# A change to a kernel

A Trainium2 kernel in Tile. Each change is traced through the code before it is run; then its result is given, and at the end why.

## The inputs

From the reference program:

~~~python
kernel_name = 'mk_gnn_resnorm_d1_gnn_r8_608c05'
~~~

The reference program's inputs, by name, type and shape:

~~~text
x: float32 [6250, 256]
src: int32 [200000]
dst: int32 [200000]
L0_gnn_W_gc: float32 [256, 256]
L0_gnn_b_gc: float32 [256]
L0_gnn_W_res: float32 [256, 256]
L0_gnn_b_res: float32 [256]
L0_gnn_Wg: float32 [256, 64]
L0_gnn_bg: float32 [64]
L0_gnn_w1: float32 [64, 256, 512]
L0_gnn_b1: float32 [64, 512]
L0_gnn_w2: float32 [64, 512, 256]
L0_gnn_b2: float32 [64, 256]
L0_gnn_gamma: float32 [256]
L0_gnn_beta: float32 [256]
~~~

## The kernel

This version passes the check below. Parts that the changes do not touch are left out, as marked.

~~~python
from contextlib import ExitStack
import concourse.bass as bass
import concourse.tile as tile
from concourse import mybir
from concourse.bass import ds
from concourse.masks import make_identity
from concourse._compat import with_exitstack
F32 = mybir.dt.float32
F32R = mybir.dt.float32r
BF16 = mybir.dt.bfloat16
FP16 = mybir.dt.float16
I32 = mybir.dt.int32
# ... lines 13 to 16 left out
PSUM = bass.MemoryType.PSUM
DRAM = bass.MemoryType.DRAM
DVE_E = mybir.EngineType.DVE
SP_E = mybir.EngineType.SP
PE_E = mybir.EngineType.PE
ACT_E = mybir.EngineType.Activation
N = 6250
TP = 125
NT = N // TP
D = 256
# ... lines 27 to 34 left out
WIN = 128
# ... lines 36 to 44 left out
SIZES = ((2, 416), (5, 384), (7, 320), (12, 288), (22, 256), (31, 224), (40, 192), (46, 160), (64, 128))
FIRST = max(s for r, s in SIZES)
MOST = -(-FIRST // 128)
HAVE = [max(r for r, s in SIZES if s > 128 * k) for k in range(1, MOST)]
ENDS = [r + sum(min(r, h) for h in HAVE) for r in HAVE]
COLS = E + sum(HAVE)
# ... lines 51 to 55 left out
def _place(r):
    return r + sum(min(r, h) for h in HAVE), 1 + sum(r < h for h in HAVE), next(s for a, s in SIZES if r < a)
# ... lines 58 to 60 left out
def _plan():
# ... lines 62 to 72 left out
    while 16.0 + 1.03 * (pe + (NGU - g) * 0.265) < (NGU - g) * 1.77:
# ... lines 74 to 88 left out
        dense.append((g, k, w, n))
# ... lines 90 to 92 left out
    while g < NGU:
# ... lines 94 to 96 left out
        gather.append((g, k))
# ... lines 98 to 112 left out
def gnn_moe_kernel(ctx, tc, x_in, src, dst, bases, nexts, firsts, parts, lasts, W_gc, b_gc, W_res, b_res, Wg, bg, w1, b1, w2, b2,
                   gamma, beta, out):
    nc = tc.nc
    V, S, G, T = nc.vector, nc.scalar, nc.gpsimd, nc.tensor
    def floor_div(o, v, by):
        V.tensor_scalar(o, v, 1.0 / by, 0.5 / by - 0.5, op0=ALU.mult, op1=ALU.add)
        V.tensor_scalar(o, o, MAGIC, MAGIC, op0=ALU.add, op1=ALU.subtract)
# ... lines 120 to 131 left out
    dram = ctx.enter_context(tc.tile_pool(name="dram", bufs=1, space=DRAM))
# ... lines 133 to 137 left out
    y_dram = dram.tile([2 * N + 128 * COLS, D], F32, name="y_dram")
    const = ctx.enter_context(tc.tile_pool(name="const", bufs=1))
# ... lines 140 to 142 left out
    G.iota(iota_f, pattern=[[1, 128]], base=0, channel_multiplier=0,
           allow_small_or_imprecise_dtypes=True)
# ... lines 145 to 151 left out
    G.iota(pidx, pattern=[[0, 1]], base=0, channel_multiplier=1,
           allow_small_or_imprecise_dtypes=True)
# ... lines 154 to 158 left out
    with tc.tile_pool(name="edges", bufs=1) as ep, ExitStack() as later:
# ... lines 160 to 171 left out
        some = ep.tile([1, 1], I32, name="some")
# ... lines 173 to 185 left out
        with tc.tile_pool(name="late", bufs=1) as lp, tc.tile_pool(name="both", bufs=2) as bp, \
                tc.tile_pool(name="deg", bufs=1) as dp, tc.tile_pool(name="hot", bufs=2) as hp, \
                tc.tile_pool(name="ld", bufs=2) as ld, \
                tc.tile_pool(name="ps_deg", bufs=1, space=PSUM) as ps_deg, \
                tc.tile_pool(name="ps_a", bufs=2, space=PSUM) as ps_a:
# ... lines 191 to 219 left out
            for k, w in enumerate((W_gc, W_res)):
# ... lines 221 to 228 left out
            for c, (g0, k, w, n) in enumerate(DENSE):
                if c == ND - 1 or DENSE[c + 1][2] != w:
                    G.memset(wide[:, DENSE[a][0]:g0 + k * n], float(w - 1))
                    wides.append((DENSE[a][0], g0 + k * n, w))
# ... lines 233 to 244 left out
            for k, values in enumerate((LOW, HIGH)):
                c = 0
                while c < NC:
                    m = 1
                    while c + m < NC and values[c + m] == values[c]:
                        m += 1
                    G.memset(limits[:, k, c:c + m], float(values[c]))
# ... lines 252 to 309 left out
            def placed():
# ... lines 311 to 314 left out
                T.transpose(pp, clip, ident)
# ... lines 316 to 319 left out
            def turned(t):
                pt = ps_a.tile([128, 2, TP], F32, name="pt")
                for k in range(2):
                    T.transpose(pt[:, k, :], state[t - t % 2][:, t % 2, k * 128:(k + 1) * 128], ident[:TP, :TP])
# ... lines 324 to 326 left out
            def project(t):
                pr = ps_a.tile([TP, 2 * D], F32, name="pr")
                for k in range(2):
                    T.matmul(pr, state["fT", t][:, k, :], wcat[:, k, :], start=(k == 0), stop=(k == 1))
# ... lines 331 to 351 left out
            off = [(S.activation, (keyg[:, g0 - GD:g0 - GD + k], dstf[:, g0:g0 + k], AF.Identity),
                    neg[:, ND + c:ND + c + 1]) for c, (g0, k) in enumerate(GATHER)]
            YR = 2 * N // 128
            def zero_rows(r, n):
                nc.sync.dma_start(out=y_dram[0:128 * YR, :].rearrange("(p r) d -> p r d", p=128)[:, r:r + n, :],
                                  in_=zeros[:, None, :D].to_broadcast([128, n, D]))
            turned(0)
            for i in range(NGR // CG):
# ... lines 360 to 384 left out
                for c in range(CG):
                    r = c % 2
                    T.matmul(degp[64 * r:64 * r + 64, :], hot_row[:, c // 2, :, r],
# ... lines 388 to 392 left out
                if i == 48:
                    zero_rows(YR - 1, 1)
                    nc.sync.dma_start(out=y_dram[128 * YR:2 * N, :], in_=zeros[:2 * N - 128 * YR, :D])
# ... lines 396 to 413 left out
            for k in range(2):
                T.matmul(pd, fold[:, k, :], dsb[:, k::2], start=(k == 0), stop=(k == 1))
# ... lines 416 to 431 left out
            T.transpose(pdm, dmax.to_broadcast([TP, 128]), ident[:TP, :TP])
# ... lines 433 to 436 left out
        def add_to_nodes(res, idx):
            G.indirect_dma_start(out=z_dram[:, :], out_offset=bass.IndirectOffsetOnAxis(ap=idx, axis=0),
                                 in_=res, in_offset=None, compute_op=ALU.add)
        with tc.tile_pool(name="xs", bufs=1) as xs, tc.tile_pool(name="hotg", bufs=2) as hg, \
                tc.tile_pool(name="res", bufs=1) as rsp, tc.tile_pool(name="rows", bufs=1) as rp, \
                tc.tile_pool(name="hotc", bufs=2) as hc, tc.tile_pool(name="cnt", bufs=1) as cp, \
                tc.tile_pool(name="ps_c", bufs=4, space=PSUM) as ps_c, \
                tc.tile_pool(name="ps_s", bufs=1, space=PSUM) as ps_s, \
                tc.tile_pool(name="ps_g", bufs=2, space=PSUM) as ps_g:
            counts = [cp.tile([128, NT, WIN], F32R, name=f"counts{i}") for i in range(2)]
            for i, t0, clear in [(0, t0, c) for t0, c in zip(range(0, NT - 10, 10), (V, G, V, G))] + \
# ... lines 448 to 451 left out
            for i in range(NR):
# ... lines 453 to 455 left out
                ring.append(r)
            def fetch(r, idx):
                G.indirect_dma_start(out=f32(r[:, :2 * D]), out_offset=None, in_=h_dram[:, :],
                                     in_offset=bass.IndirectOffsetOnAxis(ap=idx, axis=0))
            def add_rows(pg, r, hot, first, last):
                T.matmul(pg, hot, r[:, D:], start=first, stop=False)
                T.matmul(pg[:, :D], hot, r[:, :D], start=False, stop=last)
            def rows_of(col, name):
                to = rsp.tile([WIN, WIN], F32, name=name)
                V.tensor_scalar(to, iota_f, shift[:, col:col + 1], None, op0=ALU.is_equal)
                return to
            def sums_done(res, c):
                row = nc.values_load(base_i[0:1, c:c + 1], engines=(SP_E,), min_val=0, max_val=N,
                                     skip_runtime_bounds_check_because="at most N")
# ... lines 470 to 482 left out
            def left_edges():
# ... lines 484 to 487 left out
                T.transpose(pn, nmis[:, 0:1], ident)
# ... lines 489 to 497 left out
            groups = [(c, j, i) for c, (g0, k, w, n) in enumerate(DENSE) for j in range(n) for i in range(k)]
# ... lines 499 to 509 left out
            def count(g):
# ... lines 511 to 516 left out
                T.matmul(pc, los[g // PAIRS][:, r // 2, :, r % 2], hots.pop(g), start=(i == 0),
                         stop=(i == k - 1))
                if i == k - 1:
                    if j % 8 == 0:
                        _, live["at"] = nc.values_load_multi_w_load_instructions(
                            places[c:c + 1, j:j + 8], engines=(ACT_E, DVE_E), min_val=0, max_val=WIN - w,
                            skip_runtime_bounds_check_because="clipped to what the window leaves")
                    carried(1)
                    at, pc = live["at"][j % 8], pc.rearrange("p (t w) -> p t w", w=w)
                    if j == 0:
                        live["adds"], live["carry"], live["puts"] = [], [], []
                    if c == 0 and j == 0:
                        live["puts"].append(S.copy(counts[0][:, :, :w], pc).ins)
                    else:
                        if j == 0:
                            step = nc.values_load(step_i[0:1, c:c + 1], engines=(DVE_E,), min_val=0, max_val=WIN - 1,
                                                  skip_runtime_bounds_check_because="clipped to the window")
                            put = S.copy(counts[c % 2][:, :, 1:w], pc[:, :, 1:])
                            to, had = counts[c % 2][:, :, 0:1], counts[(c - 1) % 2][:, :, ds(step, 1)]
                        else:
                            put = S.copy(counts[c % 2][:, :, 1:][:, :, ds(at, w - 1)], pc[:, :, 1:])
                            to = had = counts[c % 2][:, :, ds(at, 1)]
                        for a in live["adds"]:
                            tc.declare_no_dep(put.ins, a, reason="other columns of the window")
                        live["carry"].append((to, pc[:, :, 0:1], had, j))
                        live["puts"].append(put.ins)
# ... lines 543 to 547 left out
            def carried(but):
                while len(live["carry"]) > but:
                    to, more, had, j = live["carry"].pop(0)
                    add = V.tensor_tensor(to, more, f32(had), ALU.add).ins
                    tc.add_manual_dep(add, live["puts"][j].name, SYNCED, reason="its bank, and the column of the part in front")
                    for a in live["puts"][j + 1:]:
                        tc.declare_no_dep(add, a, reason="columns behind it")
                    live["adds"].append(add)
            def multiply(c, t):
                sm, by = banks[c % 2][:, :D + 2], counts[c % 2][:TP, t, :]
                T.matmul(sm, by, hrow[:, t, D:], start=(t == 0), stop=False)
                T.matmul(sm[:, :D], by, hrow[:, t, :D], start=False, stop=(t == NT - 1))
# ... lines 560 to 565 left out
            def last_rows():
                pw, res = banks[(ND - 1) % 2][:, :D + 2], ends_met["dense"]
                T.matmul(pw, rows_of(ND, "overd"), ends_met["gather"], start=True, stop=True)
# ... lines 569 to 591 left out
            def x_turn(bank, xr, n):
                for u in range(n):
                    for k in range(2):
                        T.transpose(bank[:, (2 * u + k) * TP:(2 * u + k + 1) * TP], xr[:, u, k * 128:(k + 1) * 128],
# ... lines 596 to 599 left out
            def x_logits(bank, xT, n):
                for u in range(n):
                    for k in range(2):
                        T.matmul(bank[:TP, u * E:(u + 1) * E], xT[:, (2 * u + k) * TP:(2 * u + k + 1) * TP],
                                 wgate[:, k, :], start=(k == 0), stop=(k == 1))
            def x_top(bank, n, to, toi):
# ... lines 606 to 617 left out
                def copied():
                    V.tensor_copy(to, best[:, :n, :2])
# ... lines 620 to 654 left out
            def dense():
# ... lines 656 to 659 left out
                made_of = 1
                for q in range(HOTS - 1):
                    hot_of(q)
                    if q % 3 == 2:
                        halves(made_of)
                        made_of += 2
                S.activation(counts[0][:, NT - 10:, :], iota_f[:, None, :].to_broadcast([128, 10, WIN]), AF.Copy, scale=0.0)
                g, n = 0, DENSE[0][1] * DENSE[0][3]
                for g in range(n):
                    yield of_one_hots(0) / n, lambda g=g: count(g)
                    if g % 4 == 3:
                        yield 1.0, lambda t=made_of: halves(t)
                        made_of += 2
                for c in range(ND):
# ... lines 674 to 680 left out
                    for t in range(NT):
                        for g in todo.get(t, []):
                            yield us, lambda g=g: count(g)
                        if c == 0 and t % 2 == 0 and made_of < NT:
                            yield 1.0, lambda t=made_of: halves(t)
                            made_of += 2
                            if made_of > NT:
# ... lines 688 to 694 left out
            rows = [(i, g) for i, (g0, k) in reversed(list(enumerate(GATHER))) for g in range(g0, g0 + k)]
# ... lines 696 to 708 left out
            def gather(n):
# ... lines 710 to 722 left out
                if g == g0 + k - 1:
                    if not top:
                        T.matmul(live["pg"], live["overg"], ends_met["gather"], start=False, stop=True)
# ... lines 726 to 747 left out
            ge = later.enter_context(tc.tile_pool(name="gen", bufs=1))
# ... lines 749 to 751 left out
            with tc.For_i(0, n_groups, 1) as gi:
# ... lines 753 to 768 left out
                for k in range(2):
                    T.transpose(pe[:, k, :], ends[:, k:k + 1].to_broadcast([128, 128]), ident)
# ... lines 771 to 783 left out
                with tc.For_i(0, n_win, 1):
                    at = ge.tile([128, 1], F32, name="at")
                    V.tensor_sub(at, ends[:, 0:1], start)
# ... lines 787 to 791 left out
                    V.tensor_scalar(hot, iota_f, at, None, op0=ALU.is_equal)
# ... lines 793 to 812 left out
    ones = ctx.enter_context(tc.tile_pool(name="onepool", bufs=1)).tile([128, 128], F32, name="ones")
    V.memset(ones, 1.0)
    b1T = ctx.enter_context(tc.tile_pool(name="b1pool", bufs=1)).tile([128, 4, E], F32, name="b1T")
    xpool = ctx.enter_context(tc.tile_pool(name="xpool", bufs=1))
    x = xpool.tile([TP, NT, D], F32, name="x")
    rpool = ctx.enter_context(tc.tile_pool(name="route", bufs=1))
    ids = rpool.tile([128, COLS], I32, name="ids")
    dest = rpool.tile([128, COLS], I32, name="dest")
# ... lines 821 to 832 left out
    rtp = tc.tile_pool(name="rt", bufs=1)
# ... lines 834 to 842 left out
    going = [rt.tile([TP, E, n], BF16, name=f"going{k}") for k, n in enumerate((NA, NB))]
    for g, n in zip(going, (NA, NB)):
# ... lines 845 to 851 left out
    G.iota(dump, pattern=[[128, COLS]], base=2 * N + 1, channel_multiplier=1,
           allow_small_or_imprecise_dtypes=True)
# ... lines 854 to 864 left out
    for k, (r, s) in enumerate(SIZES):
# ... lines 866 to 869 left out
    with tc.tile_pool(name="xw", bufs=1) as xw, tc.tile_pool(name="xl", bufs=3) as xl, \
            tc.tile_pool(name="xt", bufs=4) as xt, \
            tc.tile_pool(name="ps_x", bufs=3, space=PSUM) as ps_x:
# ... lines 873 to 876 left out
        pick = [[rt.tile([TP, E, n], BF16, name=f"pick{j}{k}") for j in range(2)] for k, n in enumerate((NA, NB))]
        both = [rt.tile([TP, E, n], BF16, name=f"both{k}") for k, n in enumerate((NA, NB))]
        incl = [rt.tile([TP, E, n], BF16, name=f"incl{k}") for k, n in enumerate((NA, NB))]
# ... lines 880 to 893 left out
        def turn(t):
            pt = ps_x.tile([128, 2, TP], F32, name="ptx")
            for k in range(2):
                T.transpose(pt[:, k, :], x[:, t, k * 128:(k + 1) * 128], ident[:TP, :TP])
            turned[t] = xt.tile([128, 2, TP], F32, name="xT")
            S.copy(turned[t], pt)
        def route(t):
            pl = turned["pl"]
            for k in range(2):
                T.matmul(pl[:, t - ta, :], turned[t][:, k, :], wgate[:, k, :], start=(k == 0), stop=(k == 1))
        p0 = ps_x.tile([TP, D], F32, name="p0", bufs=1)
        assert tb - ta <= 8
        turned["pl"] = ps_x.tile([TP, tb - ta, E], F32, name="pl")
        with tc.manual_schedule():
            sums = {}
            for t0 in range(ta, tb, 2):
                n = min(2, tb - t0)
                z = xl.tile([TP, 2, D + 2], F32, name="z")
                node_dma(nc.sync, True, z[:, :n, :], node_rows(z_dram, t0, n))
                node_dma(nc.sync, True, x[:, t0:t0 + n, :], node_rows(r_dram, t0, n))
                sums[t0] = z
            nc.sync.dma_start(out=b1row, in_=b1)
            for a, b, o in spans[:-1]:
                picked(a, b, o)
            chosen(0)
            for t0, z in sums.items():
                n = min(2, tb - t0)
                V.tensor_tensor(x[:, t0:t0 + n, :], x[:, t0:t0 + n, :], bsum[:, None, :].to_broadcast([TP, n, D]),
                                ALU.add)
                s_in = xl.tile([TP, 2], F32, name="s_in")
                V.tensor_scalar_max(s_in[:, :n], z[:, :n, D], 1.0)
                S.activation(s_in[:, :n], s_in[:, :n], AF.Sqrt)
                V.reciprocal(s_in[:, :n], s_in[:, :n])
                for t in range(t0, t0 + n):
                    V.scalar_tensor_tensor(x[:, t, :], z[:, t - t0, :D], s_in[:, t - t0:t - t0 + 1], x[:, t, :],
                                           op0=ALU.mult, op1=ALU.add)
                    turn(t)
                    if t > ta + 1:
                        route(t - 2)
            for t in range(max(ta, tb - 2), tb):
                route(t)
            scanned(0)
            logit = xt.tile([TP, tb - ta, E], F32, name="logit")
            V.tensor_tensor(logit, turned["pl"], bgate[:, None, :].to_broadcast([TP, tb - ta, E]), ALU.add)
            best = xt.tile([TP, tb - ta, 8], F32, name="best")
            besti = xt.tile([TP, tb - ta, 8], U32, name="besti")
            for t in range(ta, tb):
                V.max(out=best[:, t - ta, :], in_=logit[:, t - ta, :])
                V.max_index(out=besti[:, t - ta, :], in_max=best[:, t - ta, :], in_values=logit[:, t - ta, :])
            V.tensor_copy(top[:, ta:tb, :], best[:, :, :2])
            V.tensor_copy(topi[:, ta:tb, :], besti[:, :, :2])
            for t in range(ta, tb):
                T.matmul(p0, ones[:TP, :TP], x[:, t, :], start=(t == ta), stop=(t == tb - 1))
            S.activation(c0, p0, AF.Copy, scale=1.0 / ((tb - ta) * TP))
            node_dma(nc.sync, False, x[:, ta:tb, :], node_rows(x_dram, ta, tb - ta))
            for a, b in ((0, ta), (tb, NT)):
                for t0 in range(a, b, 10):
                    n = min(10, b - t0)
                    node_dma(nc.sync, True, x[:, t0:t0 + n, :], node_rows(x_dram, t0, n))
        for k in range(4):
            pb = ps_x.tile([128, E], F32, name="pb", tag="pl")
            T.transpose(pb, b1row[:, k * 128:(k + 1) * 128], ident[:E, :E])
            S.copy(b1T[:, k, :], pb)
    with tc.using_default_side("right"):
        wp = ctx.enter_context(tc.tile_pool(name="wt", bufs=3))
        gx = ctx.enter_context(tc.tile_pool(name="gx", bufs=8))
    w1v = w1.rearrange("e (k p) h -> e p k h", p=128)
    w2v = w2.rearrange("e (k p) d -> e p k d", p=128)
    as_written = []
    def in_order(ins):
        if not as_written:
            tc.keep_in_program_order(ins)
    def first_weights(at):
        er = nc.values_load(at, engines=(SP_E, DVE_E), min_val=0, max_val=E - 1,
                            skip_runtime_bounds_check_because="an expert")
        w1s = wp.tile([128, 2, H], F32, name="w1s")
        in_order(nc.sync.dma_start(out=w1s, in_=w1v[ds(er, 1)].rearrange("o p k h -> (o p) k h")))
        b1c = gx.tile([128, 4], F32, name="b1c", bufs=4)
        V.tensor_copy(b1c, b1T[:, :, ds(er, 1)].rearrange("p c o -> p (c o)"))
        return w1s, b1c
# ... lines 974 to 981 stand in the diff
    picked(*spans[-1])
    chosen(1)
    scanned(1)
    g2 = rt.tile([TP, NT], F32, name="g2")
    V.tensor_sub(g2, top[:, :, 1], top[:, :, 0])
    S.activation(g2, g2, AF.Exp)
    g1 = rt.tile([TP, NT], F32, name="g1")
    V.tensor_scalar(g1, g2, 1.0, None, op0=ALU.add)
    V.reciprocal(g1, g1)
    V.tensor_mul(gates[:, 1, :], g2, g1)
    V.tensor_copy(gates[:, 0, :], g1)
    both_r = rt.tile([TP, 2, NT], F32, name="both_r")
    EC = 10
    with tc.tile_pool(name="ps_r", bufs=1, space=PSUM) as ps_r, tc.manual_schedule(engines={PE_E}):
        cps = ps_r.tile([128, 3, E], F32, name="cps")
        for k, n in enumerate((NA, NB)):
            T.matmul(cps[:TP, 0, :], ones_b[:TP, :TP], incl[k][:, :, n - 1], start=(k == 0), stop=(k == 1))
        def ranks(k, e0, n):
            m = (NA, NB)[k]
            rk = ps_r.tile([TP, n, m], F32, name="rk", bufs=7, padded_shape=[TP, 512 // m, m])
            T.matmul(rk, upto_b[:TP, :TP], both[k][:, e0:e0 + n, :], start=True, stop=False)
            T.matmul(rk, ones_b[:TP, :TP], incl[k][:, e0:e0 + n, :], start=False, stop=False)
            if k:
                T.matmul(rk, ones_b[:TP, :TP], incl[0][:, e0:e0 + n, NA - 1:].to_broadcast([TP, n, m]), start=False,
                         stop=False)
            return rk, k, e0, n, m
        assert NA * EC <= 512 and NB * E <= 512
        parts = [(0, e0, min(EC, E - e0)) for e0 in range(0, E, EC)] + [(1, 0, E)]
        early = [ranks(*a) for a in parts[:3]]
        cnt = rt.tile([TP, E], F32, name="cnt")
        V.tensor_copy(cnt, cps[:TP, 0, :])
        scr = rt.tile([TP, E], F32, name="scr")
        own = rt.tile([E, 1], F32, name="own")
        V.scalar_tensor_tensor(scr[:E], cnt[:E], 1.0, ident[:E, :E], op0=ALU.mult, op1=ALU.mult, accum_out=own)
        more_of = rt.tile([E, 1], F32, name="more_of")
        V.scalar_tensor_tensor(scr[:E], cnt[:E], own, ones[:E, :E], op0=ALU.is_gt, op1=ALU.mult, accum_out=more_of)
        place = rt.tile([E, 1], F32, name="place")
        V.scalar_tensor_tensor(scr[:E], cnt[:E], own, lower, op0=ALU.is_equal, op1=ALU.mult, accum_out=place)
        V.tensor_add(place, place, more_of)
        first_b = rt.tile([E, 1], F32, name="first_b")
        for k, h in enumerate(HAVE):
            V.scalar_tensor_tensor(first_b, place, float(h), first_b if k else place, op0=ALU.min, op1=ALU.add)
        T.transpose(cps[:, 1, :], first_b.to_broadcast([E, 128]), ident[:E, :E])
        at_place = rt.tile([E, E], F32, name="at_place")
        V.tensor_scalar(at_place, iota_f[:E, :E], place, None, op0=ALU.is_equal)
        T.matmul(cps[:, 2, :], number, at_place, start=True, stop=True)
        place_b = rt.tile([1, E], BF16, name="place_b")
        V.tensor_copy(place_b, cps[0:1, 1, :])
        V.tensor_copy(order, cps[0:1, 2, :])
        tmp = rt.tile([TP, 2, E, NT], F32, name="tmp")
        for a in parts:
            rk, k, e0, n, m = early.pop(0) if early else ranks(*a)
            T.matmul(rk, step_b, place_b[:, e0:e0 + n, None].to_broadcast([1, n, m]), start=False, stop=True)
            for j in range(2):
                V.tensor_tensor(tmp[:, j, e0:e0 + n, NA * k:NA * k + m], rk, pick[k][j][:, e0:e0 + n, :], ALU.mult)
        n = E
        while n > 2:
            n //= 2
            V.tensor_add(tmp[:, :, :n, :], tmp[:, :, :n, :], tmp[:, :, n:2 * n, :])
        V.tensor_add(both_r, tmp[:, :, 0, :], tmp[:, :, 1, :])
        slots_of = rt.tile([E, 1], F32, name="slots_of")
        V.scalar_tensor_tensor(scr[:E, :len(SIZES)], falls[:, 0, :], place, falls[:, 1, :], op0=ALU.is_gt,
                               op1=ALU.mult, accum_out=slots_of)
        over = rt.tile([E, 1], F32, name="over")
# ... lines 1046 to 1051 stand in the diff
        if k < 2:
            seconds_of.append(second_weights(order[0:1, r:r + 1]))
    floor_div(past, both_r, STEP)
    rank = rt.tile([TP, 2, NT], F32, name="rank")
    V.scalar_tensor_tensor(rank, past, -float(STEP), both_r, op0=ALU.mult, op1=ALU.add)
    floor_div(blk, rank, 128)
    V.scalar_tensor_tensor(inb, blk, -128.0, rank, op0=ALU.mult, op1=ALU.add)
    lack = rt.tile([TP, 2, NT], F32, name="lack")
    for k, c in enumerate(ENDS):
        V.scalar_tensor_tensor(lack, past, float(c), lack if k else blk, op0=ALU.is_ge, op1=ALU.add)
    col = rt.tile([TP, 2, NT], F32, name="col")
    V.scalar_tensor_tensor(col, past, 1.0, blk, op0=ALU.add, op1=ALU.add)
    V.scalar_tensor_tensor(col, lack, float(MOST), col, op0=ALU.is_lt, op1=ALU.mult)
    blk_b = rt.tile([TP, 2, NT], BF16, name="blk_b")
    V.tensor_scalar(blk_b, col, -1.0, None, op0=ALU.add)
    V.tensor_scalar(valid, rank, float(CAP), None, op0=ALU.is_lt)
    TB = 10
    def table(pool, id_t, id_p, blk_b, n):
        for t0 in range(0, NT, TB):
            for j in range(2):
                shape = [TP, TB // 2, 128, 2]
                q = pool.tile(shape, BF16, name="q")
                V.tensor_tensor(q, inb[:, j, t0:t0 + TB].rearrange("p (c r) -> p c r", r=2)[:, :, None, :]
                                .to_broadcast(shape), iota_2[:TP, None, :, :].to_broadcast(shape), ALU.is_equal)
                q_p = pool.tile(shape, BF16, name="q_p")
                S.activation(q_p, q, AF.Copy, scale=digit[:, j:j + 1])
                q_t = pool.tile(shape, BF16, name="q_t")
                V.tensor_tensor(q_t, q, tile_b[:, t0:t0 + TB].rearrange("p (c r) -> p c r", r=2)[:, :, None, :]
                                .to_broadcast(shape), ALU.mult)
                shape = [TP, TB // 2, n, 2]
                cols = pool.tile(shape, BF16, name="cols")
                V.tensor_tensor(cols, blk_b[:, j, t0:t0 + TB].rearrange("p (c r) -> p c r", r=2)[:, :, None, :]
                                .to_broadcast(shape), iota_2[:TP, None, :n, :].to_broadcast(shape), ALU.is_equal)
                for i in range(TB):
                    t = t0 + i
                    edge = dict(start=(t == 0 and j == 0), stop=(t == NT - 1 and j == 1))
                    T.matmul(id_t, q_t[:, i // 2, :, i % 2], cols[:, i // 2, :, i % 2], **edge)
                    T.matmul(id_p, q_p[:, i // 2, :, i % 2], cols[:, i // 2, :, i % 2], **edge)
    def tokens(pool, id_t, id_p, dump, n, ids, dest):
        idp = pool.tile([128, n], F32, name="idp")
        S.copy(idp, id_p)
        idf = pool.tile([128, n], F32, name="idf")
        V.scalar_tensor_tensor(idf, id_t, float(2 * TP), idp, op0=ALU.mult, op1=ALU.add)
        V.tensor_scalar(idp, idf, -1.0, 0.0, op0=ALU.add, op1=ALU.max)
        floor_div(idp, idp, 2)
        V.tensor_copy(ids, idp)
        V.scalar_tensor_tensor(idp, idf, 0.0, dump, op0=ALU.is_equal, op1=ALU.mult)
        V.scalar_tensor_tensor(dest, idf, -1.0, idp, op0=ALU.add, op1=ALU.add)
    with tc.tile_pool(name="rt2", bufs=2) as rt2, \
            tc.tile_pool(name="ps_id", bufs=1, space=PSUM) as ps_id, \
            tc.tile_pool(name="ps_l", bufs=1, space=PSUM) as ps_l:
        id_t = ps_id.tile([128, COLS], F32, name="id_t")
        id_p = ps_id.tile([128, COLS], F32, name="id_p")
        table(rt2, id_t, id_p, blk_b, COLS)
        for a, b, o in spans:
            V.tensor_mul(gates[:, :, a:b], gates[:, :, a:b], valid[:, :, o:o + b - a])
        tokens(rt, id_t, id_p, dump, COLS, ids, dest)
        pn = ps_l.tile([128, 1], F32, name="pn")
        T.matmul(pn, ones[:E], over, start=True, stop=True)
        V.tensor_scalar(nleft, pn[0:1, :], 0.0, None, op0=ALU.is_gt)
    rtp.__exit__(None, None, None)
    fpool = ctx.enter_context(tc.tile_pool(name="fpool", bufs=1))
    fb = fpool.tile([TP, NT, D], F32, name="fb")
    gam = fpool.tile([TP, D], F32, name="gam")
    nc.scalar.dma_start(out=gam, in_=bcast_rows(gamma, TP))
    bet = fpool.tile([TP, D], F32, name="bet")
    nc.scalar.dma_start(out=bet, in_=bcast_rows(beta, TP))
    with tc.tile_pool(name="ex", bufs=2) as xp, \
            tc.tile_pool(name="ps_t", bufs=1, space=PSUM) as ps_t, \
            tc.tile_pool(name="ps_h", bufs=4, space=PSUM) as ps_h, \
            tc.tile_pool(name="ps_y", bufs=2, space=PSUM) as ps_y:
        written = []
        def free_of_last(w):
            written.append(w)
            n = len(written)
            last = n == COLS
            if n > AHEAD and not last:
                for u in written[-AHEAD:-1]:
                    tc.declare_no_dep(w, u, reason="different rows of y_dram")
                tc.add_manual_dep(w, written[-AHEAD - 1].name, SYNCED, reason="the fourth write before")
            if last:
                for u in written[-AHEAD - 1:-1]:
                    tc.add_manual_dep(w, u.name, SYNCED, reason="all writes before")
        def kept(really):
            def start(**kw):
                w = G.indirect_dma_start(**kw)
                return tc.keep_in_program_order(w) if really else w
            return start
        def rows_in(idc, m, static=True):
            xgs = []
            for k, at in enumerate(idc):
                n = min(128, m - k * 128)
                xg = gx.tile([128, D], F32, name="xg")
                kept(static)(out=xg[:n], out_offset=None, in_=x_dram[:, :],
                             in_offset=bass.IndirectOffsetOnAxis(ap=at[:n], axis=0))
                xgs.append(xg)
            return xgs
        def turned_in(xgs, m):
            pt = ps_t.tile([128, 2, 512], F32, name="pte")
            for k, xg in enumerate(xgs):
                n = min(128, m - k * 128)
                for kk in range(2):
                    T.transpose(pt[:, kk, k * 128:k * 128 + n], xg[:n, kk * 128:(kk + 1) * 128], ident[:n, :n])
            xgT = xp.tile([128, 2, FIRST], F32, name="xgT")
# ... lines 1156 to 1162 stand in the diff
                    T.matmul(ph[:, :m], w1s[:, kk, c * 128:(c + 1) * 128], xgT[:, kk, :m], start=(kk == 0),
# ... lines 1164 to 1169 stand in the diff
                py = ps_y.tile([128, D], F32, name="py")
# ... lines 1171 to 1183 stand in the diff
            w2s, b2s = second_weights(at)
            hT, pieces = first_layer(w1s, b1_e, turned_in(rows_in(idc, m, False), m), m)
            for run in pieces + second_layer(w2s, b2s, hT, to, m, False):
                run()
        def columns(tab, e):
# ... lines 1189 to 1198 stand in the diff
                if 0 <= e < E - EARLY:
                    rows.append(rows_in(columns(ids, e + EARLY), slots_of_turn[e + EARLY]))
                first, second = [], []
                if e + 1 < E:
# ... lines 1203 to 1209 stand in the diff
                    xgTs.append(turned_in(rows[e + 2], slots_of_turn[e + 2]))
                if e % 4 == 0 and e < NT:
                    xs = x[:, e:min(e + 4, NT), :]
                    V.tensor_tensor(xs, xs, c0[:, None, :].to_broadcast([TP, min(4, NT - e), D]), ALU.subtract)
                for k in range(4):
                    for run in second[k:k + 1] + first[2 + k:3 + k]:
                        run()
                if e % 4 == 1 and e > 4 and e // 4 * 4 - 4 < NT:
                    t0 = e // 4 * 4 - 4
                    n = min(4, NT - t0)
                    G.tensor_tensor(fb[:, t0:t0 + n, :], fb[:, t0:t0 + n, :],
                                    bet[:, None, :].to_broadcast([TP, n, D]), ALU.add)
        def ahead(e):
            if e % 4 == 2:
                t0 = e // 4 * 4
                n = min(4, NT - t0)
                if n > 0:
                    for a, b in ((0, 112), (112, TP)):
                        nc.sync.dma_start(out=fb[a:b, t0:t0 + n, :], in_=node_rows(x_in, t0, n)[a:b])
            if e + 2 < E:
                seconds_of.append(second_weights(order[0:1, turns[e + 2]:turns[e + 2] + 1]))
            if e + 3 < E:
                firsts_of.append(first_weights(order[0:1, turns[e + 3]:turns[e + 3] + 1]))
        with tc.manual_schedule(engines={PE_E, ACT_E, DVE_E, SP_E}):
            as_written.append(True)
            slotted()
            as_written.clear()
        n_left = nc.values_load(nleft, min_val=0, max_val=1,
                                skip_runtime_bounds_check_because="a flag")
        with tc.For_i(0, n_left, 1), tc.tile_pool(name="all", bufs=1) as ap:
            with tc.For_i(0, E, 1) as r:
                mine = ap.tile([TP, 2, NT], F32, name="mine")
                V.tensor_scalar(mine, past, first_of[:, ds(r, 1)], None, op0=ALU.is_equal)
                V.tensor_mul(mine, mine, valid)
                V.scalar_tensor_tensor(mine, blk, 1.0, mine, op0=ALU.add, op1=ALU.mult)
                mine_b = ap.tile([TP, 2, NT], BF16, name="mine_b")
                V.tensor_scalar(mine_b, mine, -1.0, None, op0=ALU.add)
                id_t = ps_h.tile([128, FIRST], F32, name="id_h", tag="ph")[:, :FULL]
                id_p = ps_y.tile([128, D], F32, name="id_y", tag="py")[:, :FULL]
                table(ap, id_t, id_p, mine_b, FULL)
                ids8 = ap.tile([128, FULL], I32, name="ids8")
                dest8 = ap.tile([128, FULL], I32, name="dest8")
                tokens(ap, id_t, id_p, dump8, FULL, ids8, dest8)
                with tc.For_i(0, FULL, 1) as i:
                    idc = xp.tile([128, 1], I32, name="idc")
                    V.tensor_copy(idc, ids8[:, ds(i, 1)])
                    to = xp.tile([128, 1], I32, name="toc")
# ... lines 1257 to 1263 stand in the diff
        V.memset(eps, LN_EPS)
        S.activation(eps[:, 1:2], eps[:, 0:1], AF.Sqrt)
        pm = ps_m.tile([TP, D], F32, name="pm")
        pv = ps_m.tile([TP, D], F32, name="pv")
        for t0 in range(0, NT, 2):
            yr = gp.tile([TP, 2, 2, D], F32, name="yr")
            node_dma(nc.sync, True, yr.rearrange("p t j d -> p t (j d)"), node_rows(y_rows, t0, 2))
            for t in range(t0, t0 + 2):
                for j in range(2):
                    V.scalar_tensor_tensor(x[:, t, :], yr[:, t - t0, j, :], gates[:, j, t:t + 1], x[:, t, :],
                                           op0=ALU.mult, op1=ALU.add)
            sq = fl.tile([TP, 2, D], F32, name="sq", bufs=4)
            S.activation(sq, x[:, t0:t0 + 2, :], AF.Square)
            for t in range(t0, t0 + 2):
                T.matmul(pm, ones[:TP, :TP], x[:, t, :], start=(t == 0), stop=(t == NT - 1))
            for t in range(t0, t0 + 2):
                T.matmul(pv, ones[:TP, :TP], sq[:, t - t0, :], start=(t == 0), stop=(t == NT - 1))
        mean = fp.tile([TP, D], F32, name="mean")
        V.tensor_scalar(mean, pm, 1.0 / N, None, op0=ALU.mult)
        msq = fp.tile([TP, D], F32, name="msq")
        V.tensor_mul(msq, mean, mean)
        scale = fp.tile([TP, D], F32, name="scale")
        V.scalar_tensor_tensor(scale, pv, 1.0 / N, msq, op0=ALU.mult, op1=ALU.subtract)
        V.tensor_scalar(scale, scale, 0.0, BN_EPS, op0=ALU.max, op1=ALU.add)
        S.activation(scale, scale, AF.Sqrt)
        V.reciprocal(scale, scale)
        V.tensor_mul(scale, scale, gam)
        less = fp.tile([TP, D], F32, name="less")
        V.tensor_mul(less, mean, scale)
        part = {}
        groups, t0 = [], 0
        for n in [1, 2, 3] + [5] * ((NT - 10) // 5) + [3, 1]:
            groups.append((t0, n))
            t0 += n
        assert t0 == NT
        def scaled(t0, n):
            xs, fs = x[:, t0:t0 + n, :], fb[:, t0:t0 + n, :]
            V.tensor_tensor(xs, xs, scale[:, None, :].to_broadcast([TP, n, D]), ALU.mult)
            V.tensor_tensor(fs, fs, less[:, None, :].to_broadcast([TP, n, D]), ALU.subtract)
        def sums(t0, n):
            lm = fl.tile([TP, 5], F32, name="lm", bufs=3)
            for t in range(n):
                V.scalar_tensor_tensor(x[:, t0 + t, :], x[:, t0 + t, :], 1.0, fb[:, t0 + t, :], op0=ALU.mult,
                                       op1=ALU.add, accum_out=lm[:, t:t + 1])
            V.tensor_scalar(lm[:, :n], lm[:, :n], -1.0 / D, None, op0=ALU.mult)
            part[t0] = lm
        def squares(t0, n):
            ssq = fl.tile([TP, 5], F32, name="ssq", bufs=3)
            for t in range(n):
                sq = fl.tile([TP, D], F32, name="sq2")
                S.activation(sq, x[:, t0 + t, :], AF.Square, bias=part[t0][:, t:t + 1],
                             accum_out=ssq[:, t:t + 1])
            S.activation(ssq[:, :n], ssq[:, :n], AF.Sqrt, scale=1.0 / D, bias=eps[:, 0:1])
            part["ssq", t0] = ssq
        def rows_out(t0, n):
            rs, lm = part.pop(("ssq", t0)), part.pop(t0)
            V.reciprocal(rs[:, :n], rs[:, :n])
            V.tensor_mul(lm[:, :n], lm[:, :n], rs[:, :n])
            o = fl.tile([TP, 5, D], F32, name="o")
            for t in range(n):
                S.activation(o[:, t, :], x[:, t0 + t, :], AF.Identity, scale=rs[:, t:t + 1], bias=lm[:, t:t + 1])
            node_dma(nc.sync, False, o[:, :n, :], node_rows(out, t0, n))
        for i, g in enumerate(groups):
            scaled(*g)
            sums(*g)
            squares(*g)
            if i:
                rows_out(*groups[i - 1])
        rows_out(*groups[-1])
_INS = ["x", "src", "dst"] + ["L0_gnn_" + n for n in (
    "W_gc", "b_gc", "W_res", "b_res", "Wg", "bg", "w1", "b1", "w2", "b2", "gamma", "beta")]
def kernel(**inputs):
    import numpy as _np
    import concourse.bacc as _bacc
    import concourse.tile as _tile
    from concourse import mybir as _mybir
    from concourse.bass_utils import run_bass_kernel_spmd as _run
    nc = _bacc.Bacc("TRN2", target_bir_lowering=False, num_devices=1)
    arrays, args = {}, []
    def put(name, a):
        arrays[f"in_{name}_dram"] = a
        args.append(nc.dram_tensor(f"in_{name}_dram", a.shape, _mybir.dt.from_np(a.dtype), kind="ExternalInput").ap())
    for name in _INS:
        a = _np.ascontiguousarray(inputs[name])
        if name in ("src", "dst"):
            p = _np.full((NGR * 128,), N if name == "src" else PAD, a.dtype)
            p[:NE] = a
            a = _np.ascontiguousarray(p.reshape(NGR, 128).T)
        put(name, a)
        if name == "dst":
# ... lines 1354 to 1364 left out
            for c, (g0, k, w, n) in enumerate(DENSE):
# ... lines 1366 to 1375 left out
~~~

## The check

Each version is built for the chip and then run in the instruction-level simulator with its race detector on. The run must end, and the outputs must be finite and agree with the reference within bounds. A version can fail by a data race, a semaphore race, a deadlock, NaN or inf, wrong values, a read of memory that it has not written, or a refusal by the build. The simulator fills memory that was never written with NaN and refuses most reads of bytes that still belong to an earlier tile. Tile gives a tile its slot at its first write; tiles of one tag take their slots in the order in which the code first writes them, while other ready work may be reordered; a deadlock over slots is found when the kernel is built.

## Change 1, to the kernel above

~~~diff
--- before.py
+++ after.py
@@ -974,8 +974,8 @@
     def second_weights(at):
         er = nc.values_load(at, engines=(SP_E,), min_val=0, max_val=E - 1,
                             skip_runtime_bounds_check_because="an expert")
-        w2s = wp.tile([128, 4, D], F32, name="w2s")
-        b2s = wp.tile([128, D], F32, name="b2s")
+        w2s = wp.tile([128, 4, D], F32, name="w2s", bufs=4)
+        b2s = wp.tile([128, D], F32, name="b2s", bufs=4)
         in_order(nc.sync.dma_start(out=w2s, in_=w2v[ds(er, 1)].rearrange("o p k d -> (o p) k d")))
         in_order(nc.sync.dma_start(out=b2s, in_=b2[ds(er, 1), :].to_broadcast([128, D])))
         return w2s, b2s
@@ -1046,6 +1046,9 @@
         V.tensor_tensor(over, own, slots_of, ALU.is_gt)
     kinds = list(zip([0] + HAVE[::-1], HAVE[::-1] + [E]))
     turns = [r for _, r in sorted(((r - a + 0.5) / (b - a), r) for a, b in kinds for r in range(a, b))]
+    halves_of = [r for r in turns if 0 < _place(r)[2] % 128 <= 64]
+    beside = dict(zip(halves_of[::2], halves_of[1::2]))
+    turns = [q for r in turns if r not in beside.values() for q in ([r, beside[r]] if r in beside else [r])]
     firsts_of, seconds_of = [], []
     for k, r in enumerate(turns[:3]):
         firsts_of.append(first_weights(order[0:1, r:r + 1]))
@@ -1156,7 +1159,8 @@
             V.tensor_copy(xgT[:, :, :m], pt[:, :, :m])
             return xgT
         def first_layer(w1s, b1_e, xgT, m):
-            hT = xp.tile([128, 4, FIRST], F32, name="hT")
+            hT = hT_of[made_of[0] % 3]
+            made_of[0] += 1
             def piece(c):
                 ph = ps_h.tile([128, FIRST], F32, name="ph")
                 for kk in range(2):
@@ -1164,6 +1168,26 @@
                              stop=(kk == 1))
                 S.activation(hT[:, c, :m], ph[:, :m], AF.Gelu, bias=b1_e[:, c:c + 1])
             return hT, [lambda c=c: piece(c) for c in range(4)]
+        made_of = [0]
+        hT_of = [xp.tile([128, 4, MOST * 128 - 64], F32, name=f"hT{i}", bufs=1) for i in range(3)]
+        for hT in hT_of:
+            G.memset(hT, 0.0)
+        def write_rows(py, at, n, b2s, to, ordered, static):
+            ys = xp.tile([128, D], F32, name="ys", bufs=6)
+            V.tensor_add(ys[:n], py[at:at + n], b2s[at:at + n])
+            w = kept(ordered)(out=y_dram[:, :], out_offset=bass.IndirectOffsetOnAxis(ap=to[:n], axis=0),
+                              in_=ys[:n], in_offset=None)
+            if static:
+                free_of_last(w.ins)
+        def side_by_side(es):
+            py = ps_y.tile([128, D], F32, name="py")
+            for c in range(4):
+                for i, e in enumerate(es):
+                    k = slots_of_turn[e] // 128
+                    T.matmul(py[64 * i:64 * i + 64], hTs[e][:, c, k * 128:k * 128 + 64], seconds_of[e][0][:, c, :],
+                             start=(c == 0), stop=(c == 3))
+            for i, e in enumerate(es):
+                write_rows(py, 64 * i, slots_of_turn[e] % 128, seconds_of[e][1], columns(dest, e)[-1], False, True)
         def second_layer(w2s, b2s, hT, to, m, static):
             def block(k):
                 n = min(128, m - k * 128)
@@ -1171,13 +1195,7 @@
                 for c in range(4):
                     T.matmul(py[:n], hT[:, c, k * 128:k * 128 + n], w2s[:, c, :], start=(c == 0),
                              stop=(c == 3))
-                ys = xp.tile([128, D], F32, name="ys", bufs=6)
-                V.tensor_add(ys[:n], py[:n], b2s[:n])
-                w = kept(k == 0 and static)(out=y_dram[:, :],
-                                         out_offset=bass.IndirectOffsetOnAxis(ap=to[k][:n], axis=0),
-                                         in_=ys[:n], in_offset=None)
-                if static:
-                    free_of_last(w.ins)
+                write_rows(py, 0, n, b2s, to[k], k == 0 and static, static)
             return [lambda k=k: block(k) for k in range(len(to))]
         def expert(at, idc, to, m):
             w1s, b1_e = first_weights(at)
@@ -1189,10 +1207,10 @@
             c, n, m = _place(turns[e])
             return [tab[:, c + k:c + k + 1] for k in range(n)]
         slots_of_turn = [_place(r)[2] for r in turns]
+        hTs = []
         def slotted():
             rows = [rows_in(columns(ids, e), slots_of_turn[e]) for e in range(EARLY)]
             xgTs = [turned_in(rows[0], slots_of_turn[0])]
-            hTs = []
             for e in range(-1, E):
                 if e >= 0:
                     ahead(e)
@@ -1203,7 +1221,11 @@
                     hT, first = first_layer(*firsts_of[e + 1], xgTs[e + 1], slots_of_turn[e + 1])
                     hTs.append(hT)
                 if e >= 0:
-                    second = second_layer(*seconds_of[e], hTs[e], columns(dest, e), slots_of_turn[e], True)
+                    alone = turns[e] not in beside and turns[e] not in beside.values()
+                    to = columns(dest, e)
+                    second = second_layer(*seconds_of[e], hTs[e], to if alone else to[:-1], slots_of_turn[e], True)
+                    if turns[e] in beside.values():
+                        second.append(lambda e=e: side_by_side((e - 1, e)))
                 for run in first[:2]:
                     run()
                 if e + 2 < E:
@@ -1257,7 +1279,7 @@
                     V.tensor_copy(to, dest8[:, ds(i, 1)])
                     expert(order[0:1, ds(r, 1)], [idc], [to], 128)
     y_rows = y_dram[0:2 * N, :].rearrange("(n j) d -> n (j d)", j=2)
-    with tc.tile_pool(name="fin", bufs=1) as fp, tc.tile_pool(name="gat", bufs=8) as gp, \
+    with tc.tile_pool(name="fin", bufs=1) as fp, tc.tile_pool(name="gat", bufs=7) as gp, \
             tc.tile_pool(name="fl", bufs=2) as fl, \
             tc.tile_pool(name="ps_m", bufs=1, space=PSUM) as ps_m, tc.manual_schedule():
         eps = fp.tile([TP, 2], F32, name="eps")
~~~

### Trace

1. The hunks, in order.
- `second_weights`: tags `w2s` and `b2s` in `wp` go from 3 to 4 slots.
- `halves_of`, `beside`, `turns`: places with a last block of 1 to 64 rows are paired and made adjacent.
- `first_layer`: `hT` comes from three fixed tiles, by `made_of[0] % 3`.
- New: `hT_of` (width `MOST * 128 - 64`, zeroed by `G.memset`), `write_rows`, `side_by_side` (tag `py` in `ps_y`, partitions 0 and 64).
- `block` calls `write_rows` with `at = 0`.
- `hTs` moves out of `slotted`.
- `slotted`: paired turns drop their last block; the second of a pair appends `side_by_side((e - 1, e))`.
- `gat` goes from 8 to 7 slots.

2. The pairing. The line setting `E` is left out; the last `SIZES` row is `(64, 128)`, which covers 64 places. Sizes modulo 128: 416→32 (r 0–1), 384→0, 320→64 (r 5–6), 288→32 (r 7–11), 256→0, 224→96, 192→64 (r 31–39), 160→32 (r 40–45), 128→0. That gives 2+2+5+9+6 = 24 entries, 12 pairs, none left over. `FIRST = 416`, `MOST = 4`, `HAVE = [46, 22, 5]`. The rebuilt `turns` holds each r once, with `beside[r]` directly behind r. So `(e - 1, e)` is the pair. Paired sizes are at least 160, so `to[:-1]` keeps one block or more.

3. The count of writes. `COLS = 64 + 73 = 137`. Each paired turn loses one write in `second_layer` and regains it in `side_by_side` with `static` True. `free_of_last` is still called 137 times and `n == COLS` is met at the last write. The `declare_no_dep` claim of different rows holds, since each write still uses its own column of `dest`.

4. The loop `for k in range(4): second[k:k + 1]`. The longest paired list, m = 416, has 3 blocks plus `side_by_side`, which makes 4. Every entry runs.

5. The reads of `hT`. The width is 512 − 64 = 448. `side_by_side` reads `k * 128:k * 128 + 64` with `k = m // 128`: for 416, columns 384:448, just inside; for 320, 256:320; for 160, 128:192. `S.activation` writes only `:m`, so at m = 416 columns 416:448 have no such writer. `G.memset(hT, 0.0)` writes the whole tile under the same name first. Later those columns hold finite values of an earlier turn. A stationary column feeds one output partition only, and `write_rows` reads n rows, so the surplus rows never reach `y_dram`.

6. The rotation of `hT_of`. `hTs[j]` is `hT_of[j % 3]`. In trip e, `first` writes `hTs[e + 1]`, while `side_by_side` reads `hTs[e - 1]` and `hTs[e]`. At e = 1 the indices are 2, 0, 1; at e = 33 they are 1, 2, 0; at e = 63 `first` is empty. All are distinct. `hTs[e - 1]` is overwritten as `hTs[e + 2]` in trip e + 1, after the reads in program order, and Tile tracks that write-after-read on the tile.

7. The slots of `w2s` and `b2s`. Trip e starts with `ahead(e)`, which loads `seconds_of[e + 2]`, while e − 1, e and e + 1 are still live. That needs 4 slots. Three would close a cycle under the manual schedule; `bufs=4` closes the suspicion. The load in trip e + 1 waits on the readers of e − 1, the last of them issued in trip e.

8. The two accumulation groups in `py`. The tile is [128, 256] fp32, 1 KiB of one bank. The order is c=0 i=0 (start), c=0 i=1 (start), c=1 i=0, and so on. Does the second start clear the first group's bits? The Trainium skill, "PSUM — Partial Sum Buffer", states that the start flag clears the bank only on the quadrants the matmul writes, and that groups in different quadrants are independent. Group 0 writes quadrants 0–1 and group 1 quadrants 2–3, each 64 partitions exactly. Both contract over partitions 0–127, so they are column tiles of one row tile. That page warns of collisions between row tiles and allows column tiles on disjoint partitions. The output start 64 is a legal tile position. The sums are right.

9. The new add at `at = 64`: `V.tensor_add(ys[:n], py[64:64 + n], b2s[64:64 + n])`, with n = 32 or 64. One input is in PSUM and one in SBUF. `b2s` is broadcast to all 128 partitions, so rows 64 onward are written and equal. The Trainium skill, "VectorE: DVE Perf Modes", states that the compiler refuses differing start partitions among SBUF inputs, and that the hang needs two SBUF inputs in different quadrants. Here there is one SBUF input, and both inputs start at 64. The output starts at 0. That page tracks the output's start quadrant apart from the inputs' and holds an instruction whose quadrants change. The Trainium skill, "DVE: scalar operands, raw-bit mode, write accounting and state across instructions", counts engine channels from the instruction's start partition. All operands span n partitions from quadrant boundaries, so row p + 64 lands in row p. Its neighbours on VectorE are the add at `at = 0`, which reads other partitions of the same `py` and writes another `ys` slot, and the `xgT` copy, on other tiles.

10. The scatter. `ys[:n]` and `to[:n]` both start at partition 0. For turn e, `columns(dest, e)[-1]` is block `m // 128`, the same k as in step 5: m = 288 has 3 columns, the last is k = 2, n = 32. Rows and indices match for both members of the pair. The writes pass `ordered` False, as blocks with k > 0 did; block 0 of each turn keeps its order.

11. The fallback loop. `expert` is traced once inside `For_i`, with `made_of[0] = 64`, so it uses `hT_of[1]`, columns `:128`, written and then read in the same trip. The tile is allocated outside the loop, as `dest` and `past` are.

12. Space. `w2s` adds 4096 bytes and `b2s` 1024 bytes per partition. `hT` goes from 2 × 6656 = 13312 to 3 × 7168 = 21504 bytes, 8192 more. The expert phase grows by 13312 bytes. The printed tiles there are `x` and `fb` 102400, `wp` 32768 (12288 per three `w1s` slots if H = 512 gives 4096 each, plus 16384 and 4096), `gx` about 8300, `xgT` 6656, `hT` 21504, `ys` 6144, `gam` and `bet` 2048, and the pool `all` about 8600. That is about 184 KiB against about 208 KiB, without the `const` and `route` tiles, whose lines are left out. In the final phase `wp` persists with 5120 more and `gat` frees 4096, a net 1024 bytes; that total cannot be formed. PSUM stays at 2 + 4 + 2 banks.

13. Weighing. Steps 2 to 11 found no fault: the counts agree, unwritten columns are zeroed, the slots suffice and the groups sit in separate quadrants. The riskiest new access is the interleaved pair in `py`, closed by `py[64 * i:64 * i + 64]`. Next is the read up to column 448, closed by `G.memset(hT, 0.0)`. What remains is space in the final phase, which would show as a refusal by the build, and the partition shift of step 9. The forecast is a pass.

Verdict before the run: it passes the check (chance of passing: 72 in 100).

### Result

The version passed the check. It also gave the right result on a Trainium2 chip.

## Why change 1 passed

A near version deadlocked:

~~~text
DeadlockException: Deadlock detected!
Tile w2s_19640 (needed by I-19642, InstDMACopy from kernel.py::979) is waiting for a slot of tag 'w2s' (without tag= or offset=, a tile's tag is its name) of pool 'wt' (bufs=3); all of that tag's slots are held by w2s_19430, w2s_19495, w2s_19566.
Tile xg_19931 (needed by I-19934, InstDMACopy from kernel.py::1140) is waiting for a slot of tag 'xg' (without tag= or offset=, a tile's tag is its name) of pool 'gx' (bufs=8); all of that tag's slots are held by xg_19578, xg_19652, xg_19656, xg_19737, xg_19808, xg_19812, xg_19877, xg_19881.
[cut]
~~~

From that version to this one:

~~~diff
--- before.py
+++ after.py
@@ -975,6 +975,6 @@
         er = nc.values_load(at, engines=(SP_E,), min_val=0, max_val=E - 1,
                             skip_runtime_bounds_check_because="an expert")
-        w2s = wp.tile([128, 4, D], F32, name="w2s")
-        b2s = wp.tile([128, D], F32, name="b2s")
+        w2s = wp.tile([128, 4, D], F32, name="w2s", bufs=4)
+        b2s = wp.tile([128, D], F32, name="b2s", bufs=4)
         in_order(nc.sync.dma_start(out=w2s, in_=w2v[ds(er, 1)].rearrange("o p k d -> (o p) k d")))
         in_order(nc.sync.dma_start(out=b2s, in_=b2[ds(er, 1), :].to_broadcast([128, D])))
@@ -1280,5 +1280,5 @@
                     expert(order[0:1, ds(r, 1)], [idc], [to], 128)
     y_rows = y_dram[0:2 * N, :].rearrange("(n j) d -> n (j d)", j=2)
-    with tc.tile_pool(name="fin", bufs=1) as fp, tc.tile_pool(name="gat", bufs=8) as gp, \
+    with tc.tile_pool(name="fin", bufs=1) as fp, tc.tile_pool(name="gat", bufs=7) as gp, \
             tc.tile_pool(name="fl", bufs=2) as fl, \
             tc.tile_pool(name="ps_m", bufs=1, space=PSUM) as ps_m, tc.manual_schedule():
~~~

`side_by_side((e - 1, e))` lengthens the life of `seconds_of[e - 1]`: its `w2s` is read by the paired matmuls and its `b2s` by `write_rows` in trip e, one trip later than before. Trip e opens with `ahead(e)`, which loads `seconds_of[e + 2]`. At that point the code has e − 1, e, e + 1 and e + 2 live, four tiles per tag, and `bufs=4` supplies four slots. In the kernel before the change, every reader of e − 1 was written in trip e − 1, so three slots sufficed.

The rule comes from the code and the message: a tile waits for a slot of its tag until a holder's last reader is done. The near version kept the pool's `bufs=3`. There `w2s_19640` waits while `w2s_19430`, `w2s_19495` and `w2s_19566` hold all three slots. These are likely e + 2 against e − 1, e and e + 1; the message names no turn. The reader that would free the oldest slot is written after the load, inside `tc.manual_schedule`, which likely holds that order. The `xg_19931` wait is likely a consequence.

`b2s` has the same lifetime, but the printed message does not name it; four slots for `w2s` alone is not run.

The trace in hindsight. Step 7 decided it: four live tiles, closed by `bufs=4`; its cycle rested on unprinted behaviour of `manual_schedule`.

Step 2 is false in "`HAVE = [46, 22, 5]`": the test `s > 128 * k` is strict, giving [46, 12, 2]. Step 3 is therefore false in "`COLS = 64 + 73 = 137`" and "137 times": 64 + 60 = 124. Its conclusion stands, as pairing keeps the write count.

Step 5 is false in "Later those columns hold finite values of an earlier turn": no turn is wider than `FIRST = 416`, so columns 416:448 stay zero, and only the surplus columns of narrower turns can hold an earlier turn's values. Step 9's list of neighbours on VectorE leaves out the `b1c` copy that the next trip's `ahead` writes; it is on another tile, so the conclusion stands.

Step 2 inferred E = 64; step 12 assumed H = 512 and omitted unprinted tiles. Step 12's list of printed tiles also leaves out `ones`, `b1T`, `ids` and `dest`, so it is false that the lines of all `route` tiles are left out; these four add about 2.5 KiB. The build settles the space doubt; the chip's right result supports steps 8 and 9.

To carry over. When a change moves a tile's last reader into a later trip of a loop that prefetches under a manual schedule, recount the tiles of that tag live at the prefetch and compare the count with `bufs`.
